# A change to a kernel

A Trainium2 kernel in Tile for eight cores. Each change is traced through the code before it is run; then its result is given, and at the end why.

## The inputs

From the reference program:

~~~python
kernel_name = 'mk_xattn_seq_d1_seqx_r4_954da3'
~~~

The reference program's inputs, by name, type and shape, before any split over the cores:

~~~text
x: bfloat16 [16, 112, 1024]
ctx_4096: bfloat16 [16, 375, 1024]
L0_xattn_Wq: bfloat16 [1024, 1024]
L0_xattn_Aq: bfloat16 [1024, 16]
L0_xattn_Bq: bfloat16 [16, 1024]
L0_xattn_Wk: bfloat16 [1024, 256]
L0_xattn_Ak: bfloat16 [1024, 16]
L0_xattn_Bk: bfloat16 [16, 256]
L0_xattn_Wv: bfloat16 [1024, 256]
L0_xattn_Av: bfloat16 [1024, 16]
L0_xattn_Bv: bfloat16 [16, 256]
L0_xattn_Wo: bfloat16 [1024, 1024]
L0_xattn_Ao: bfloat16 [1024, 16]
L0_xattn_Bo: bfloat16 [16, 1024]
~~~

## The kernel

This version passes the check below.

~~~python
import concourse.bass as bass
from concourse import act_sets, mybir
from concourse.libnrt import (
    PhysicalAddress,
    get_dma_mask_from_physical,
    logical_to_physical_core_id,
)
BF = mybir.dt.bfloat16
F32 = mybir.dt.float32
ALU = mybir.AluOpType
ACTF = mybir.ActivationFunctionType
AX = mybir.AxisListType
ALL = ("core_a", "core_b", "hbm")
NB, SQ, ST, H = 2, 112, 375, 1024
TT = 125
TR = 384
KC = 8
EXP_LN_SET = [a.name for a in act_sets.SETS].index("natural_log_exp_and_others")
SCALE = 1.0 / 32.0**0.5
class Task:
    __slots__ = ("eng", "dur", "mode", "deps", "emit", "prio", "want", "frees", "rel", "n", "t0", "t1", "grp", "banks", "name", "feeds")
    def __init__(self, eng, dur, emit, deps=(), mode="F", prio=0, want=None, frees=False, rel=0.0, grp=None, name="", feeds=None):
        self.eng, self.dur, self.emit, self.deps = eng, dur, emit, [d for d in deps if d is not None]
        self.mode, self.prio, self.want, self.frees, self.rel = mode, prio, want, frees, rel
        self.grp, self.name, self.feeds = grp, name, feeds
        self.t0 = self.t1 = None
LAT = {"PE": 0.22, "ACT": 0.2, "DVE": 0.2, "POOL": 0.25}
SWITCH = 0.108
SWPEN, LOOK, RELAX = 0.0, 0.9, 0.0
def schedule(tasks):
    free_at = {"PE": 0.0, "ACT": 0.0, "DVE": 0.0, "POOL": 0.0}
    bank = [0.0] * 8
    mode = "F"
    left = list(tasks)
    order = []
    def ready(t):
        r = t.rel
        for d in t.deps:
            if d.t1 is None:
                return None
            r = max(r, d.t1 + (LAT[d.eng] if d.eng != t.eng else (0.0 if t.eng == "PE" else 0.06)))
        return r
    while left:
        best = None
        for t in left:
            r = ready(t)
            if r is None:
                continue
            pick = None
            if t.want:
                for w in t.want:
                    m = max(bank[x] for x in w)
                    if pick is None or m < pick[0] - 1e-9:
                        pick = (m, w)
                if pick[0] == float("inf"):
                    continue
                r = max(r, pick[0])
            s = max(r, free_at[t.eng])
            p = t.prio
            if t.eng == "PE":
                s = max(s, 0.0)
                if t.mode != mode:
                    p += SWPEN
                if t.feeds and free_at[t.feeds] > s + LOOK:
                    p += RELAX
                if t.feeds and t.mode == mode:
                    p -= 1000
            k2 = (s, p)
            if best is None or k2 < best[0]:
                best = (k2, t, s, pick)
        k2, t, s, pick = best
        t.t0 = s
        d = t.dur
        if t.eng == "PE" and t.mode != mode:
            d += SWITCH
            mode = t.mode
        t.t1 = s + d
        free_at[t.eng] = t.t1
        if pick:
            t.grp["banks"] = pick[1]
            for x in pick[1]:
                bank[x] = float("inf")
        if t.frees:
            for x in t.grp["banks"]:
                bank[x] = t.t1 + LAT[t.eng]
        order.append(t)
        left.remove(t)
    order.sort(key=lambda t: t.t0)
    return order
MM = [(6,), (7,)]
EARLY = [(0,), (1,), (2,), (3,), (4,), (5,), (6,), (7,)]
TRIO = [(0, 1, 2), (3, 4, 5)]
STAGES = [(0, 0, 512), (0, 512, 512), (1, 0, 256), (1, 256, 256), (1, 512, 256), (1, 768, 256)]
def plan(E):
    T = []
    def add(eng, dur, emit, deps=(), **kw):
        t = Task(eng, dur, emit, deps, **kw)
        T.append(t)
        return t
    def psum(grp, dt=F32):
        p = E["ps"][:, grp["banks"][0]]
        return p if dt == F32 else p.bitcast(dt)
    def mm(*a, **k):
        E["nc"].tensor.matmul(*a, **k)
    def pe_chunks(n, per, f, deps, prio, want, mode="F", rel=0.0, name="", last=()):
        grp, prev = {}, None
        for i in range(n):
            prev = add("PE", per[i] if isinstance(per, (list, tuple)) else per, lambda i=i: f(grp, i),
                       list(deps) + [prev] + (list(last) if i == n - 1 else []), mode=mode, prio=prio + 0.001 * i,
                       want=want if i == 0 else None, rel=rel[i] if isinstance(rel, (list, tuple)) else rel, grp=grp, name=name)
        return grp, prev
    def evac(eng, dur, emit, grp, deps, prio, frees=True, name=""):
        return add(eng, dur, emit, deps, prio=prio, grp=grp, frees=frees, name=name)
    def lora_a(a, rhs, n, dst, deps, prio, want, d_pe, d_ev, name, rel=0.0):
        def f(grp, i):
            p = psum(grp)
            for s in range(2):
                for j in range(4):
                    mm(p[32 * j : 32 * j + 32, :n], lhsT=a(2 * j + s), rhs=rhs(2 * j + s), start=s == 0, stop=s == 1,
                       tile_position=(0, 32 * j))
        grp, last = pe_chunks(1, d_pe, f, deps, prio, want, mode="C", name=name, rel=rel)
        return evac("ACT", d_ev, lambda: E["nc"].scalar.mul(dst(), psum(grp)[:, :n], 2.0), grp, [last], prio, name="e" + name)
    def k_lora(b, deps, prio, want, rel):
        return lora_a(lambda k: E["akv"][:, k, :], lambda k: E["ctxT"][b][:, k, :], ST, lambda: E["hT"][b][:], deps, prio,
                      want, 0.39, 0.36, "hk%d" % b, rel=rel)
    def k_proj(b, c, deps, hdep, prio, rel, want):
        def f(grp, i):
            p = psum(grp)
            for k in range(4 * i, min(9, 4 * i + 4)):
                if k < KC:
                    mm(p[:, :ST], lhsT=E["wk"][:, k, c * 128 : c * 128 + 128], rhs=E["ctxT"][b][:, k, :], start=k == 0,
                       stop=False)
                else:
                    mm(p[:, :ST], lhsT=E["b4"]["Bk"][:, c * 128 : c * 128 + 128], rhs=E["hT"][b][:], start=False,
                       stop=True)
        grp, last = pe_chunks(3, [0.77, 0.77, 0.195], f, deps, prio, want, rel=rel, name="K%d%d" % (b, c), last=[hdep])
        return evac("ACT", 0.36, lambda: E["nc"].scalar.copy(E["kt"][b][c][:], psum(grp)[:, :ST]), grp, [last], prio, name="eK")
    def v_proj(b, i, deps, hdep, prio, rel, want):
        tsl = slice(i * TT, (i + 1) * TT)
        def f(grp, s):
            p = psum(grp)
            for k in range(5 * s, min(9, 5 * s + 5)):
                if k < KC:
                    mm(p[:TT, :256], lhsT=E["ctxT"][b][:, k, tsl], rhs=E["wv"][:, k, :], start=k == 0, stop=False)
                else:
                    mm(p[:TT, :256], lhsT=E["hT"][b][:, tsl], rhs=E["b4"]["Bv"][:], start=False, stop=True)
        grp, last = pe_chunks(2, [0.655, 0.525], f, deps, prio, want, rel=rel, name="V%d%d" % (b, i), last=[hdep])
        return evac("ACT", 0.26, lambda: E["nc"].scalar.copy(E["v_sb"][b][i][:], psum(grp)[:TT, :256]), grp, [last], prio, name="eV")
    def q_group(c, g, deps, hdep, prio, rel, want):
        def f(grp, s):
            p = psum(grp)
            for k in range(4 * s, min(9, 4 * s + 4)):
                for j in range(4):
                    col = (4 * c + j) * 128 + g * 32
                    if k < KC:
                        lt, r = E["wq"][:, k, col : col + 32], E["xT"][:, k]
                    else:
                        lt, r = E["b4"]["Bq"][:, col : col + 32], E["hqT"][:]
                    mm(p[32 * j : 32 * j + 32, : NB * SQ], lhsT=lt, rhs=r, start=k == 0, stop=k == KC,
                       tile_position=(0, 32 * j))
        grp, last = pe_chunks(3, [0.46, 0.46, 0.12], f, deps, prio, want, mode="C", rel=rel + [0.0], name="Q%d%d" % (c, g), last=[hdep])
        return evac(
            "ACT", 0.24,
            lambda: E["nc"].scalar.mul(E["qt"][c][:, :, g, :], psum(grp)[:, : NB * SQ].rearrange("p (b q) -> p b q", b=NB), SCALE),
            grp, [last], prio, name="eQ",
        )
    def s_max(b, c, h0, deps, prio):
        nh = min(MU, 16 - h0)
        grp = {}
        def f():
            b0 = grp["banks"][0]
            for jj in range(nh):
                g, j = divmod(h0 + jj, 4)
                r = slice(32 * j, 32 * j + 32)
                mm(E["ps"][:SQ, b0 + jj, :ST], lhsT=E["qt"][c][r, b, g, :], rhs=E["kt"][b][c][r, :], start=True, stop=True)
        def ev():
            b0 = grp["banks"][0]
            E["nc"].vector.tensor_reduce(
                out=E["nm"][:SQ, b, c].rearrange("p g (j s) -> p (g j) s", s=32)[:, h0 : h0 + nh, 0],
                in_=E["ps"][:SQ, b0 : b0 + nh, :ST], axis=AX.X, op=ALU.max, negate=True,
            )
        t = add("PE", 0.19, f, deps, mode="R", prio=prio, want=MW, grp=grp, name="M%d%d" % (b, c), feeds="DVE")
        return evac("DVE", 0.065 + 0.39 * nh, ev, grp, [t], prio, name="eM")
    def s_pre(b, c, deps, prio):
        def f(grp, i):
            p = psum(grp, BF)
            for g in range(4):
                E["nc"].tensor.transpose(p[:, g * SQ : (g + 1) * SQ], E["nm"][:SQ, b, c, g, :], E["ident"][:SQ, :SQ])
        grp, last = pe_chunks(1, 0.23, f, deps, prio, MM, name="P")
        def ev():
            E["nc"].vector.tensor_copy(E["nmt"][b][c][:], psum(grp, BF)[:, : 4 * SQ])
            E["pt", b, c] = E["wp"].tile([TT, 12, 4 * SQ], BF, tag="pt", name="pt")
        return evac("DVE", 0.3, ev, grp, [last], prio - 50, name="eP")
    def s_exp(b, c, u, deps, pdeps, prio):
        grp = {}
        def f():
            b0 = grp["banks"][0]
            for jj in range(EU):
                i, j = divmod(EU * u + jj, 4)
                r = slice(32 * j, 32 * j + 32)
                mm(E["ps"][:TT, b0 + jj, : 4 * SQ], lhsT=E["kt"][b][c][r, i * TT : (i + 1) * TT],
                   rhs=E["qt"][c][r, b].rearrange("p g q -> p (g q)"), start=True, stop=False)
            for jj in range(EU):
                i, j = divmod(EU * u + jj, 4)
                r = slice(32 * j, 32 * j + 32)
                mm(E["ps"][:TT, b0 + jj, : 4 * SQ], lhsT=E["sel"][r, :TT], rhs=E["nmt"][b][c][r, :], start=False, stop=True)
        def ev():
            b0 = grp["banks"][0]
            E["nc"].scalar.activation(out=E["pt", b, c][:, EU * u : EU * u + EU, :], in_=E["ps"][:TT, b0 : b0 + EU, : 4 * SQ],
                                      func=ACTF.Exp)
        t = add("PE", 0.46, f, list(deps) + pdeps, mode="R", prio=prio, want=EW, grp=grp, name="E%d%d" % (b, c), feeds="ACT")
        return evac("ACT", 0.05 + 0.373 * EU, ev, grp, [t] + pdeps, prio, name="eE")
    def den_sum(b, c, deps, prio):
        def first():
            E["ds", b, c] = E["wp"].tile([TT, 4, 4 * SQ], BF, tag="ds", name="ds")
            pt = E["pt", b, c]
            E["nc"].gpsimd.tensor_tensor(E["ds", b, c][:], pt[:, 0:4], pt[:, 4:8], op=ALU.add)
        def second():
            E["nc"].gpsimd.tensor_tensor(E["ds", b, c][:], E["ds", b, c][:], E["pt", b, c][:, 8:12], op=ALU.add)
        t = add("POOL", 3.55, first, deps[:3], prio=prio, name="s1")
        return add("POOL", 3.55, second, deps[3:4] + [t], prio=prio, name="s2")
    def pv(b, c, deps, prio, want, last):
        w = 2 * SQ
        outs = []
        ds = den_sum(b, c, deps, prio) if (b, c) in DENSUM else None
        deps = list(deps) + [ds]
        for h in range(2):
            ctx = {}
            def f(grp, i, h=h, ctx=ctx):
                p = psum(grp)
                off = 0 if i == 0 else w
                if i == 0 and ds is not None:
                    for j in range(4):
                        mm(p[32 * j : 32 * j + 32, :w], lhsT=E["ones"][:TT, 0:32], rhs=E["ds", b, c][:, j, h * w : h * w + w],
                           start=True, stop=True, tile_position=(0, 32 * j))
                    return
                for i3 in range(3):
                    for j in range(4):
                        kv = 4 * c + j
                        l = E["ones"][:TT, 0:32] if i == 0 else E["v_sb"][b][i3][:, kv * 32 : kv * 32 + 32]
                        mm(p[32 * j : 32 * j + 32, off : off + w], lhsT=l, rhs=E["pt", b, c][:, 4 * i3 + j, h * w : h * w + w],
                           start=i3 == 0, stop=i3 == 2, tile_position=(0, 32 * j))
            grp, pe = pe_chunks(2, [0.35 if ds is None else 0.12, 0.35], f, deps, prio + 0.1 * h, want, mode="C", name="PV%d%d" % (b, c))
            def ln(grp=grp, ctx=ctx):
                ctx["rd"] = E["wp"].tile([128, w], F32, tag="rd", name="rd")
                E["nc"].scalar.activation(out=ctx["rd"][:], in_=psum(grp)[:, :w], func=ACTF.Ln)
            def ex(ctx=ctx):
                E["nc"].scalar.activation(out=ctx["rd"][:], in_=ctx["rd"][:], func=ACTF.Exp, scale=-1.0)
            dst = lambda h=h: E["at"][b][c][:, 2 * h : 2 * h + 2, :].rearrange("p g q -> p (g q)")
            first = [t for t in T if t.name == "PV%d%d" % (b, c) and t.grp is grp][0]
            t_ln = add("ACT", 0.24, ln, [pe], prio=prio - 60, name="ln")
            t_ex = add("ACT", 0.28, ex, [t_ln], prio=prio - 60, name="ex")
            if last:
                def mul(grp=grp, ctx=ctx, dst=dst):
                    E["nc"].vector.tensor_tensor(dst(), psum(grp)[:, w : 2 * w], ctx["rd"][:], op=ALU.mult)
                outs.append(evac("DVE", 0.3, mul, grp, [pe, t_ex], prio - 60, name="mul"))
            else:
                def cp(grp=grp, ctx=ctx):
                    ctx["oc"] = E["wp"].tile([128, w], F32, tag="oc", name="oc")
                    E["nc"].vector.tensor_copy(ctx["oc"][:], psum(grp)[:, w : 2 * w])
                def mul(ctx=ctx, dst=dst):
                    E["nc"].gpsimd.tensor_tensor(dst(), ctx["oc"][:], ctx["rd"][:], op=ALU.mult)
                t_cp = evac("DVE", 0.3, cp, grp, [pe, t_ln], prio - 60, name="cp")
                outs.append(add("POOL", 0.65, mul, [t_cp, t_ex], prio=prio, name="pm"))
        return outs
    def o_lora(b, deps, prio, want):
        def mk():
            E["ho", b] = E["wp"].tile([128, SQ], BF, tag="hoT", name="hoT")
            return E["ho", b][:]
        return lora_a(lambda k: E["ao"][:, k // 4, k % 4, :], lambda k: E["at"][b][k // 4][:, k % 4, :], SQ, mk, deps, prio,
                      want, 0.12, 0.15, "ho%d" % b)
    def o_proj(s, deps, hdep, prio, want, after=()):
        b, c0, w = STAGES[s]
        nsl = slice(c0, c0 + w)
        grp, prev = {}, None
        for k in range(KC + 1):
            def f(k=k):
                p = psum(grp)
                if k < KC:
                    mm(p[:SQ, :w], lhsT=E["at"][b][k // 4][:, k % 4, :], rhs=E["wo"][:, k // 4, k % 4, nsl], start=k == 0, stop=False)
                else:
                    mm(p[:SQ, :w], lhsT=E["ho", b][:], rhs=E["b4"]["Bo"][:, nsl], start=False, stop=True)
            d = [hdep] if k == KC else [deps[k // 2]]
            prev = add("PE", 0.000513 * w, f, d + [prev] + (list(after) if k == 0 else []), prio=prio + 0.001 * k + (PR["O1b"] if b and k > 3 else 0),
                       want=want if k == 0 else None, grp=grp, name="O%d" % s)
        def ev():
            E["nc"].vector.tensor_tensor(E["osb"][:, 2 * b + c0 // 512, c0 % 512 : c0 % 512 + w], psum(grp)[:SQ, :w], E["x_sb"][:, b, nsl], op=ALU.add)
        return evac("DVE", 0.07 + 0.00104 * w, ev, grp, [prev], prio - 60, name="eO")
    R = REL
    def warm_up():
        for _ in range(12):
            mm(E["ps"][:, 7, :], lhsT=E["warm"][:, :128], rhs=E["warm"][:], start=True, stop=True)
    add("PE", 5.0, warm_up, prio=-2000, rel=0.9, name="W")
    cpA = [
        add("DVE", 0.1, lambda n=n, d=d, o=o: E["nc"].vector.tensor_copy(E[d][:, :, o : o + 16], E["raw"][n][:]), prio=-5, rel=r, name="A")
        for n, d, o, r in (("Ak", "akv", 0, R["Ak"]), ("Av", "akv", 16, R["Av"]), ("Aq", "aq", 0, R["Aq"]))
    ]
    hk0 = k_lora(0, cpA[:2], 2, EARLY, R["c0"])
    hq = lora_a(lambda k: E["aq"][:, k, :], lambda k: E["xT"][:, k], NB * SQ, lambda: E["hqT"][:], cpA[2:], 3, EARLY, 0.23, 0.24, "hq", rel=R["x"])
    K = {(0, 0): k_proj(0, 0, (), hk0, PR["K00"], R["wk"], EARLY)}
    Q = {(0, g): q_group(0, g, (), hq, PR["Q0"] + 0.1 * g, R["wq0"], EARLY) for g in range(4)}
    K[0, 1] = k_proj(0, 1, (), hk0, PR["K01"], R["wk"], EARLY)
    for g in range(4):
        Q[1, g] = q_group(1, g, (), hq, PR["Q1"] + 0.1 * g, R["wq1"], MM)
    hk1 = k_lora(1, cpA[:2], PR["hk1"], MM, R["c1"])
    K[1, 0] = k_proj(1, 0, (), hk1, PR["K10"], R["c1"], MM)
    V = {(0, i): v_proj(0, i, (), hk0, PR["V0"] + PR["dV"] * i, R["wv"], MM) for i in range(3)}
    K[1, 1] = k_proj(1, 1, (), hk1, PR["K11"], R["c1"], MM)
    for i in range(3):
        V[1, i] = v_proj(1, i, (), hk1, PR["V1"] + PR["dV"] * i, R["wv"], MM)
    nmp, X, A = {}, {}, {}
    seq = [(0, 0), (0, 1), (1, 0), (1, 1)]
    for s, (b, c) in enumerate(seq):
        ms = []
        for u in range((15 + MU) // MU):
            h0 = MU * u
            gs = sorted({h // 4 for h in range(h0, min(16, h0 + MU))})
            ms.append(s_max(b, c, h0, [K[b, c]] + [Q[c, g] for g in gs], PR["M%d" % s] + 0.5 * u))
        nmp[b, c] = s_pre(b, c, ms, PR["P%d" % s])
    for s, (b, c) in enumerate(seq):
        X[b, c] = [
            s_exp(b, c, u, [K[b, c]] + [Q[c, g] for g in range(4)], [nmp[b, c]], PR["E%d" % s] + 0.5 * u) for u in range(12 // EU)
        ]
        A[b, c] = pv(b, c, X[b, c] + [V[b, i] for i in range(3)], PR["PV%d" % s], MM if s < 3 else EARLY, b == 1 or DIRECT)
        if c == 1:
            d = A[b, 0] + A[b, 1]
            ho = o_lora(b, d, PR["O%d" % b] - 0.5, MM if b == 0 else EARLY)
            for i, st in enumerate(STAGES):
                if st[0] == b:
                    o_proj(i, d, ho, PR["O%d" % b] + 0.1 * i, MM if b == 0 else EARLY,
                           d[1:] if b == 0 else [t for t in T if t.eng == "PE" and t.name == "E11"])
    return T
REL = dict(Ak=10.6, Av=11.1, Aq=11.5, c0=5.0, x=9.9, wk=6.6, wq0=[9.9, 13.1], wq1=[16.3, 17.9], c1=20.6, wv=14.7)
PR = dict(
    K00=4, Q0=5, K01=6, Q1=7, T1=8, hk1=9, K10=10, V0=11, dV=0.1, PV0=12, K11=13, PV1=14, O0=17, V1=17.9, PV2=18, PV3=20, O1=22, O1b=0,
    M0=-100, M1=-90, M2=-80, M3=-70, E0=-90, E1=-80, E2=-70, E3=-60, P0=-100, P1=-90, P2=-80, P3=-70,
)
DENSUM = ((0, 0), (0, 1), (1, 0))
DIRECT = True
MU, EU, MW, EW = 3, 3, TRIO, TRIO
def input_shard_spec():
    return {"x": (ALL, None, None), "ctx_4096": (ALL, None, None)}
def kernel(tc, ins, outs):
    nc = tc.nc
    x, ctx = ins["x"], ins["ctx_4096"]
    W = {k: ins["L0_xattn_" + k] for k in ("Wq", "Aq", "Bq", "Wk", "Ak", "Bk", "Wv", "Av", "Bv", "Wo", "Ao", "Bo")}
    out = outs[0]
    with (
        tc.sbuf_pool(name="const", bufs=1) as cp,
        tc.sbuf_pool(name="work", bufs=2) as wp,
        tc.psum_pool(name="ps", bufs=1) as pp,
    ):
        recv = cp.tile([SQ, 4, 7, 512], BF, name="recv")
        ps = pp.tile([128, 8, 512], F32, name="ps")
        osb = body(tc, nc, cp, wp, ps, x, ctx, W)
        with tc.collective(replica_groups=[list(range(8))], sems=len(STAGES), shared_outs=[recv[:]]) as cc:
            exchange(tc, nc, cc, osb, recv, out)
def body(tc, nc, cp, wp, ps, x, ctx, W):
    x_sb = cp.tile([SQ, NB, H], BF, name="x_sb")
    wk = cp.tile([128, KC, 256], BF, name="wk")
    wv = cp.tile([128, KC, 256], BF, name="wv")
    wq = cp.tile([128, KC, 1024], BF, name="wq")
    wo = cp.tile([128, 2, 4, 1024], BF, name="wo")
    ident = cp.tile([128, 128], BF, name="ident")
    ones = cp.tile([128, 128], BF, name="ones")
    raw = {n: cp.tile([128, KC, 16], BF, name="raw" + n) for n in ("Ak", "Av", "Aq")}
    akv = cp.tile([128, KC, 32], BF, name="akv")
    aq = cp.tile([128, KC, 32], BF, name="aq")
    ao = cp.tile([128, 2, 4, 32], BF, name="ao")
    b4 = {n: cp.tile([128, w], BF, name="b4" + n) for n, w in (("Bk", 256), ("Bv", 256), ("Bq", 1024), ("Bo", 1024))}
    nm = cp.tile([128, NB, 2, 4, 128], BF, name="nm")
    warm = cp.tile([128, 512], BF, name="warm")
    nc.vector.memset(warm[:], 0.0)
    nc.vector.memset(b4["Bk"][:], 0.0)
    nc.vector.memset(b4["Bv"][:], 0.0)
    nc.vector.memset(b4["Bq"][:], 0.0)
    nc.vector.memset(aq[:], 0.0)
    nc.vector.memset(ao[:], 0.0)
    nc.vector.memset(b4["Bo"][:], 0.0)
    nc.vector.memset(nm[:], 0.0)
    nc.gpsimd.memset(ident[:], 0.0)
    nc.gpsimd.affine_select(
        out=ident[:], in_=ident[:], compare_op=ALU.not_equal, fill=1.0, base=0,
        pattern=[[-1, 128]], channel_multiplier=1,
    )
    def ld_b(n, r0, eng):
        for j in range(4):
            eng.dma_start(out=b4[n][32 * j + r0 : 32 * j + r0 + 16, :], in_=W[n][:, :])
    ld_b("Bk", 0, nc.gpsimd)
    ld_b("Bq", 0, nc.gpsimd)
    nc.gpsimd.memset(ones[:], 1.0)
    sel = cp.tile([128, 128], BF, name="sel")
    nc.gpsimd.memset(sel[:], 0.0)
    for j in range(4):
        nc.gpsimd.memset(sel[32 * j : 32 * j + 1, :], 1.0)
    ctx_rows = ctx[:, :, :].rearrange("b t f -> (b t) f")
    ctx_t = [cp.tile([128, KC, TR], BF, name=f"ctxt{b}") for b in range(NB)]
    off = [0, NB * ST - TR]
    ctxT = [ctx_t[b][:, :, b * ST - off[b] : b * ST - off[b] + ST] for b in range(NB)]
    xT = cp.tile([128, KC, NB * SQ], BF, name="xT")
    def ld_ctx(b):
        nc.sync.dma_start_transpose(out=ctx_t[b][:], in_=ctx_rows[off[b] : off[b] + TR, :])
    pk = lambda w: w[:, :].rearrange("(k p) n -> p k n", k=KC)
    def ld_wq(eng, c, h):
        cs = slice(c * 512, c * 512 + 512)
        eng.dma_start(out=wq[:, 4 * h : 4 * h + 4, cs], in_=pk(W["Wq"])[:, 4 * h : 4 * h + 4, cs])
    ld_ctx(0)
    nc.scalar.dma_start(out=wk[:], in_=pk(W["Wk"]))
    ld_wq(nc.scalar, 0, 0)
    nc.scalar.add_instruction(
        mybir.InstLoadActFuncSet(name=nc.get_next_instruction_name(), act_func_set_id=EXP_LN_SET, ins=[], outs=[])
    )
    nc.sync.dma_start_transpose(out=xT[:], in_=x[:, :, :].rearrange("b q f -> (b q) f"))
    for n in ("Ak", "Av", "Aq"):
        nc.sync.dma_start(out=raw[n][:], in_=W[n][:, :].rearrange("(k p) r -> p k r", k=KC))
    ld_wq(nc.sync, 0, 1)
    nc.sync.dma_start(out=wv[:], in_=pk(W["Wv"]))
    ld_b("Bv", 16, nc.sync)
    for h in range(2):
        ld_wq(nc.sync, 1, h)
    ld_ctx(1)
    wo_v = W["Wo"][:, :].rearrange("(c j g d) n -> c j d g n", c=2, j=4, g=4)
    for c in range(2):
        for j in range(4):
            nc.sync.dma_start(out=wo[32 * j : 32 * j + 32, c], in_=wo_v[c, j])
    nc.sync.dma_start(out=x_sb[:], in_=x[:, :, :].rearrange("b q f -> q b f"))
    ld_b("Bo", 0, nc.gpsimd)
    ao_v = W["Ao"][:, :].rearrange("(c j g d) r -> c j d g r", c=2, j=4, g=4)
    for c in range(2):
        for j in range(4):
            nc.gpsimd.dma_start(out=ao[32 * j : 32 * j + 32, c, :, 0:16], in_=ao_v[c, j])
    hT = [cp.tile([128, ST], BF, name=f"hT{b}") for b in range(NB)]
    hqT = cp.tile([128, NB * SQ], BF, name="hqT")
    kt = [[cp.tile([128, ST], BF, name=f"kt{b}{c}") for c in range(2)] for b in range(NB)]
    v_sb = [[cp.tile([TT, 256], BF, name=f"v{b}{i}") for i in range(3)] for b in range(NB)]
    qt = [cp.tile([128, NB, 4, SQ], BF, name=f"qt{c}") for c in range(2)]
    nmt = [[cp.tile([128, 4 * SQ], BF, name=f"nmt{b}{c}") for c in range(2)] for b in range(NB)]
    at = [[cp.tile([128, 4, SQ], BF, name=f"at{b}{c}") for c in range(2)] for b in range(NB)]
    osb = cp.tile([SQ, 4, 512], BF, name="osb")
    mm = nc.tensor.matmul
    env = dict(
        nc=nc, ps=ps, wp=wp, ident=ident, ones=ones, x_sb=x_sb, wk=wk, wv=wv, wq=wq, wo=wo, akv=akv,
        aq=aq, ao=ao, b4=b4, nm=nm, ctxT=ctxT, xT=xT, hT=hT, hqT=hqT, kt=kt, v_sb=v_sb, qt=qt, nmt=nmt, at=at, osb=osb, sel=sel, raw=raw, warm=warm,
    )
    order = schedule(plan(env))
    with tc.manual_schedule(
        engines={mybir.EngineType.PE, mybir.EngineType.Activation, mybir.EngineType.DVE, mybir.EngineType.Pool}
    ):
        for t in order:
            t.emit()
    return osb
def exchange(tc, nc, cc, osb, recv, out):
    ov = out[:, :, :].rearrange("(r b) q n -> b q r n", b=NB)
    for arm in tc.SwitchCoreId([mybir.EngineType.Pool, mybir.EngineType.SP]):
        rank = arm.logical % 8
        base = arm.logical - rank
        phys = [logical_to_physical_core_id(base + r, arm.node_id_4, trn_type="TRN2") for r in range(8)]
        masks = [get_dma_mask_from_physical(phys[r], phys[0]) for r in range(8)]
        if rank == 0:
            cc.wait_entry_barrier(synchronizes=[recv[:]])
            total = sum(bin(m).count("1") for m in masks[1:])
            for s, (b, c0, w) in enumerate(STAGES):
                i, o = 2 * b + c0 // 512, c0 % 512
                nc.sync.dma_start(out=out[b, :, c0 : c0 + w], in_=osb[:, i, o : o + w])
                cc.wait_inc(cc.sems[s], total, acquire=[recv[:, i, :, o : o + w]])
                nc.sync.dma_start(out=ov[b][:, 1:8, c0 : c0 + w], in_=recv[:, i, :, o : o + w])
        else:
            pa = PhysicalAddress.from_phys(phys[0], node_id=arm.node_id_4)
            for s, (b, c0, w) in enumerate(STAGES):
                i, o = 2 * b + c0 // 512, c0 % 512
                cc.remote_dma(
                    recv[:, i, rank - 1, o : o + w], osb[:, i, o : o + w], remote_sem=cc.sems[s],
                    pid=pa.pnc, routing_id=pa.rid, dma_engine_mask=masks[rank],
                )
~~~

## The check

Each version is built for the chip and then run in the instruction-level simulator with its race detector on. The run must end, and the outputs must be finite and agree with the reference within bounds. A version can fail by a data race, a semaphore race, a deadlock, NaN or inf, wrong values, a read of memory that it has not written, or a refusal by the build. The simulator fills memory that was never written with NaN and refuses most reads of bytes that still belong to an earlier tile. Tile gives a tile its slot at its first write; tiles of one tag take their slots in the order in which the code first writes them, while other ready work may be reordered; a deadlock over slots is found when the kernel is built. The race detector takes semaphore waits and drains, with what follows from them, as order. Queue order serves between TensorE's matmuls and transposes, except in the row-tile case below; on another engine it does not order a compute instruction's write after an earlier compute instruction's read, whatever the distance. It also counts as data races, when nothing orders them, two engines on one PSUM bank and 32-partition quadrant, reads included; two matmuls from different row tiles of one tiling mode into one bank and quadrant; and two Pool instructions in which different Q7 cores both read or both write the same 16 partitions, the cores being counted from each operand's start partition. A wait on an engine's compute instruction covers its earlier compute instructions. Most reads of SBUF or PSUM bytes last written under another tensor's name are refused, padding included.

## Change 1, to the kernel above

~~~diff
--- before.py
+++ after.py
@@ -18,19 +18,20 @@
 EXP_LN_SET = [a.name for a in act_sets.SETS].index("natural_log_exp_and_others")
 SCALE = 1.0 / 32.0**0.5
 class Task:
-    __slots__ = ("eng", "dur", "mode", "deps", "emit", "prio", "want", "frees", "rel", "n", "t0", "t1", "grp", "banks", "name", "feeds")
-    def __init__(self, eng, dur, emit, deps=(), mode="F", prio=0, want=None, frees=False, rel=0.0, grp=None, name="", feeds=None):
+    __slots__ = ("eng", "dur", "mode", "deps", "emit", "prio", "want", "frees", "rel", "n", "t0", "t1", "grp", "banks", "name", "feeds", "jp")
+    def __init__(self, eng, dur, emit, deps=(), mode="F", prio=0, want=None, frees=False, rel=0.0, grp=None, name="", feeds=None, jp=None):
         self.eng, self.dur, self.emit, self.deps = eng, dur, emit, [d for d in deps if d is not None]
         self.mode, self.prio, self.want, self.frees, self.rel = mode, prio, want, frees, rel
-        self.grp, self.name, self.feeds = grp, name, feeds
+        self.grp, self.name, self.feeds, self.jp = grp, name, feeds, jp
         self.t0 = self.t1 = None
 LAT = {"PE": 0.22, "ACT": 0.2, "DVE": 0.2, "POOL": 0.25}
 SWITCH = 0.108
+OVERLAP = {"MM": 0.03, "ME": 0.27, "EM": 0.03, "EE": 0.23}
 SWPEN, LOOK, RELAX = 0.0, 0.9, 0.0
 def schedule(tasks):
     free_at = {"PE": 0.0, "ACT": 0.0, "DVE": 0.0, "POOL": 0.0}
     bank = [0.0] * 8
-    mode = "F"
+    mode, prev = "F", None
     left = list(tasks)
     order = []
     def ready(t):
@@ -71,9 +72,13 @@
         k2, t, s, pick = best
         t.t0 = s
         d = t.dur
-        if t.eng == "PE" and t.mode != mode:
-            d += SWITCH
-            mode = t.mode
+        if t.eng == "PE":
+            if t.mode != mode:
+                d += SWITCH
+                mode = t.mode
+            elif t.jp and prev and prev.jp and prev.jp[1] != t.jp[1] and s - prev.t1 < 0.02:
+                d = OVERLAP[prev.jp[0] + t.jp[0]]
+            prev = t
         t.t1 = s + d
         free_at[t.eng] = t.t1
         if pick:
@@ -89,7 +94,7 @@
     return order
 MM = [(6,), (7,)]
 EARLY = [(0,), (1,), (2,), (3,), (4,), (5,), (6,), (7,)]
-TRIO = [(0, 1, 2), (3, 4, 5)]
+DUO = [(0, 1), (2, 3), (4, 5)]
 STAGES = [(0, 0, 512), (0, 512, 512), (1, 0, 256), (1, 256, 256), (1, 512, 256), (1, 768, 256)]
 def plan(E):
     T = []
@@ -179,7 +184,7 @@
                 out=E["nm"][:SQ, b, c].rearrange("p g (j s) -> p (g j) s", s=32)[:, h0 : h0 + nh, 0],
                 in_=E["ps"][:SQ, b0 : b0 + nh, :ST], axis=AX.X, op=ALU.max, negate=True,
             )
-        t = add("PE", 0.19, f, deps, mode="R", prio=prio, want=MW, grp=grp, name="M%d%d" % (b, c), feeds="DVE")
+        t = add("PE", 0.19, f, deps, mode="R", prio=prio, want=MW, grp=grp, name="M%d%d" % (b, c), feeds="DVE", jp=("M", h0 // 2 % 2))
         return evac("DVE", 0.065 + 0.39 * nh, ev, grp, [t], prio, name="eM")
     def s_pre(b, c, deps, prio):
         def f(grp, i):
@@ -208,7 +213,7 @@
             b0 = grp["banks"][0]
             E["nc"].scalar.activation(out=E["pt", b, c][:, EU * u : EU * u + EU, :], in_=E["ps"][:TT, b0 : b0 + EU, : 4 * SQ],
                                       func=ACTF.Exp)
-        t = add("PE", 0.46, f, list(deps) + pdeps, mode="R", prio=prio, want=EW, grp=grp, name="E%d%d" % (b, c), feeds="ACT")
+        t = add("PE", 0.46, f, list(deps) + pdeps, mode="R", prio=prio, want=EW, grp=grp, name="E%d%d" % (b, c), feeds="ACT", jp=("E", u % 2))
         return evac("ACT", 0.05 + 0.373 * EU, ev, grp, [t] + pdeps, prio, name="eE")
     def den_sum(b, c, deps, prio):
         def first():
@@ -337,7 +342,7 @@
 )
 DENSUM = ((0, 0), (0, 1), (1, 0))
 DIRECT = True
-MU, EU, MW, EW = 3, 3, TRIO, TRIO
+MU, EU, MW, EW = 2, 2, DUO, DUO
 def input_shard_spec():
     return {"x": (ALL, None, None), "ctx_4096": (ALL, None, None)}
 def kernel(tc, ins, outs):
~~~

### Trace

1. Hunks in order.
 - `Task` gains a `jp` slot and argument, which touch no buffer.
 - `OVERLAP` is added. `schedule` keeps `prev` and shortens a PE task's modelled duration, so `t0` values and emission order change.
 - `TRIO` becomes `DUO = [(0, 1), (2, 3), (4, 5)]`, covering PSUM banks 0 to 5 in pairs.
 - `s_max` and `s_exp` pass `jp`.
 - `MU, EU, MW, EW = 2, 2, DUO, DUO` alters head counts per unit, the PSUM slices, the `nm` and `pt` slices, and the length of the list `X[b, c]`.

2. Names. `TRIO` was used only in the `MU, EU, MW, EW` line, which now says `DUO`. `DUO` stands at module level before it. `prev` in `schedule` starts as None, and `prev.jp` is read only after `prev and`. The four keys MM, ME, EM and EE cover every pair of letters. No name fault.

3. `s_max` loops. The caller uses `range((15 + MU) // MU)` = 17 // 2 = 8 units, h0 = 0, 2, ..., 14, with `nh = min(MU, 16 - h0)` = 2 each time.
 - First unit: heads 0 and 1, row tiles 0 and 1, banks b0 and b0+1.
 - Middle, h0 = 6: g = 1, j = 2 and 3.
 - Last, h0 = 14: g = 3, j = 2 and 3.
 The reduce writes `[:, h0 : h0 + nh, 0]`, so all 16 columns of `nm` are covered. `gs` names the one Q group that each unit reads.

4. `s_exp` loops. `range(12 // EU)` gives 6 units, and `divmod(EU * u + jj, 4)` runs from (0,0) to (2,3). Unit 5 writes `pt` rows 10 and 11, so 0 to 11 are all covered. The activation reads `b0 : b0 + EU`, two banks, both written by that unit's matmuls. The free size is 4*112 = 448 fp32, inside 512.

5. Do two row tiles meet in one bank? Within a unit each `jj` has its own bank, and the start matmul and the `sel` matmul for that `jj` use the same `r`, hence the same row tile. The Trainium skill's PSUM page says different row tiles must not write one bank at once; here neighbours in one unit go to different banks. Between units a bank is handed back only by an evacuation (`frees`), which reads both banks. The next matmul therefore waits on DVE or ACT, which waited on the earlier matmuls. Closed.

6. Accumulation. `start=True` on the first matmul of a bank clears that bank's quadrants, and no other group is open in it. Interleaving the two banks does no harm.

7. Who else relies on the number of exp units? `pv` receives `X[b, c] + [V...]`, and `den_sum` uses `deps[:3]` and `deps[3:4]`. With EU = 3, units 0 to 2 cover rows 0 to 8 and unit 3 covers rows 9 to 11. With EU = 2, `first` reads `pt[:, 0:4]` and `pt[:, 4:8]`, which need units 0 to 3, yet only 0 to 2 are listed. `second` reads rows 8 to 11, units 4 and 5, yet only unit 3 and `first` are listed. The dependency list is now too short.

8. Does that break the run? These deps only feed `schedule`, which sorts by `t0`. Real waits come from program order of emission. `first` is correct if unit 3's activation is emitted before it, even if it has not finished. Pool runs only `s1` and `s2` (`DIRECT` removes `pm`), so normally s1.t0 = eE2.t1 + 0.2. The test is whether eE3 starts less than 0.2 after eE2 ends.

9. Stage (0,0) with T = end of the last M00 evacuation, assuming Q1 is done. The DVE evacuation takes 0.845.
 - M01 units 0 to 2 hold the pairs. If `eP` goes next on DVE and runs T+0.845 to T+1.145, E00 is ready at T+1.345.
 - M01 unit 3 takes the pair freed at T+1.045.
 - The next pair frees at T+2.19. E unit 0 (-90) beats M unit 4 (-88), and eE0 is 2.87 to 3.67.
 - E unit 1 starts at 3.035; eE1 is 3.715 to 4.51.
 - E unit 2 starts at 3.87, done 4.33; eE2 is 4.55 to 5.35.
 - The last pair is free at 3.88. E unit 3 has -88.5 against M unit 4's -88, so it runs next on PE, 4.33 to 4.56, ready for ACT at 4.78.
 - eE3 starts at 5.35, back to back, before s1 at 5.55. Emission order is right here.

10. Does a low-priority PE chunk break it? Suppose a K chunk of 0.77 plus 0.108 runs from 2.65. Then E unit 1 starts at 3.53 and ends at 4.10. By then two pairs are free, and units 2 and 3 follow at 4.10 and 4.33. Unit 3 is still queued behind unit 2. ACT prefers `eE` at -88.5 over `eK` or `eV` when both are ready.

11. A worse case: M01 has placed only three units when E starts. Unit 3 ties with M unit 3 at -88.5 and loses, being later in the list. It then takes the pair that eE1 frees: ready at eE1 end + 0.2 + 0.46 + 0.22 = 0.88, against eE2's end at about 0.80. The gap is 0.08, under 0.2. A chunk inserted just there would exceed it, and `first` would then read `pt` rows 6 and 7 unwritten. Open: the full schedule decides.

12. `second`: its start is at least s1.t0 + 3.55 + 0.06, about 3.8 after eE2 ends. Unit 5 starts about 1.8 after in step 9. There is about 2 µs of margin.

13. Stages (0,1) and (1,0) have the same priority offsets (M2 and E1 at -80, M3 and E2 at -70), so M of the next pair again tends to lead by about four units and E units 2 and 3 tend to go together.

14. `pt` slots, bufs=2: the third `pt` needs PV00 emitted. `s2` of (0,0) ends near T+12.8, and E10 follows E01, starting near T+20. PV00 comes earlier, so no slot cycle shows.

15. Forecast. Indices, banks, row tiles and operands hold. The riskiest access is `pt[:, 4:8]` in `first` with `deps[:3]`. Tile's program-order tracking makes it sound wherever eE3 is emitted first, and E unit 3's priority of -88.5 against M unit 4's -88 gives that order in the traced stage. A PE chunk at a bad moment in any of three stages would instead give an unwritten read. A pass is slightly more likely, with a real residue of risk.

Verdict before the run: it passes the check (chance of passing: 51 in 100).

### Result

The version read memory that it had not written, or went out of bounds.

~~~text
concourse.bass_interp.WorkerFailure: Worker process crashed during simulation: 1 (exit code 1), 2 (exit code 1), 3 (exit code 1), 4 (exit code 1), 5 (exit code 1), 6 (exit code 1), 7 (exit code 1), 8 (exit code 1)
Worker 1 raised RuntimeError: Attempt to read data for sbuf tensor pt_848 (id: 60) accessed memory that's potentially conflicting with
- pt_619 (line 197, id: 54)
(The other workers' errors are in this exception's `raised`, and on stderr.)
~~~

## Trying a fix

Steps 7 and 11 found this fault: `EU` = 2 makes `deps[:3]` in `den_sum` too short. The read tile is pt_848, and pt_619, made at line 197, is the earlier `pt` tile whose bytes were still there; the third stage, (1,0), is the likely reader.

~~~diff
--- before.py
+++ after.py
@@ -223,6 +223,7 @@
         def second():
             E["nc"].gpsimd.tensor_tensor(E["ds", b, c][:], E["ds", b, c][:], E["pt", b, c][:, 8:12], op=ALU.add)
-        t = add("POOL", 3.55, first, deps[:3], prio=prio, name="s1")
-        return add("POOL", 3.55, second, deps[3:4] + [t], prio=prio, name="s2")
+        n = (7 + EU) // EU
+        t = add("POOL", 3.55, first, deps[:n], prio=prio, name="s1")
+        return add("POOL", 3.55, second, deps[n : 12 // EU] + [t], prio=prio, name="s2")
     def pv(b, c, deps, prio, want, last):
         w = 2 * SQ
~~~

With `EU` = 2, `n` is 4, so `first` follows the exps of rows 0 to 7, and `second` names units 4 and 5, rows 8 to 11. Emission then puts every `pt` write before its Pool read. The sums start later in the model, so a `PV` could slip behind the exps that reuse its `pt` slot and deadlock; the third and fourth tiles seem to keep about 2 µs of room. Chance of passing: 85 in 100.

The patched version passed the check.

The pass confirms that complete unit lists are enough with `MU` and `EU` at 2 and the pairs kept; the patched version was not run on a chip. It cures the fault, adds no dependency beyond the rows read, and gives up no part of the change. It does not show which of the two sums read too early, and each slice was not tested alone. The stage follows from the message: `pt` has two slots, so (0,0) and (0,1) are the first users of theirs, and of the three `DENSUM` stages only (1,0) can meet the bytes of an earlier `pt` tile. The forecast's "about 2 µs of room" is an estimate without a printed derivation.

## Why change 1 failed

The rule that decides, from the code: `schedule` sorts by `t0` and the code emits in that order, so a reader not listed after its writer may be emitted before it. Tile then has no earlier write to wait for. With `EU = 3` the fixed slices named every writer, which protected both sums. A chip would be harmed too: Pool would add stale exponentials into the denominators (not run).

The trace in hindsight. Step 7 found the short lists and step 8 the condition. Step 11 even described a 0.08 gap that one inserted PE chunk pushes past 0.2. The weak point is step 13: "E units 2 and 3 tend to go together" carried stage (0,0) over to the later stages from equal `PR` offsets alone. No timeline was run there, although PV, V, K and O chunks compete for PE. `schedule` picks by `(s, p)`, so a chunk that can start earlier goes ahead of an E unit still waiting for banks, whatever its priority.

Step 9 covers one stage and assumes Q1 finished. Step 12 drew its margin from that stage too. Step 14's "T+20" for E10 has no derivation. By the code's durations, sixteen `eM` of 0.845 and three `eP` of 0.3 after T fill DVE to about T+14.4, so E10 could come several µs before T+20. The pass of the patched version shows that no slot deadlock came of it.

Step 15 then rested a pass on one traced stage. An unlisted dependency needed a proof for all three `DENSUM` passes.

To carry over. When a change alters how many rows each unit writes, recount every fixed slice of the unit list, such as `deps[:3]`, against the rows its reader takes. If emission order comes from those lists, treat a missing writer as a fault unless every pass is shown to order it.
